# A change to a kernel

A Trainium2 kernel in raw Bass for eight cores. Each change is traced through the code before it is run; then its result is given, and at the end why.

## The inputs

From the reference program:

~~~python
kernel_name = 'mk_seq_postln_d1_jaxref_1024_b1b399'
~~~

The reference program's inputs, by name, type and shape, before any split over the cores:

~~~text
L0_attn_x: float32 [4, 4096, 1024]
L0_attn_ln1_g: float32 [1024]
L0_attn_ln1_b: float32 [1024]
L0_attn_wq: float32 [1024, 1024]
L0_attn_wk: float32 [1024, 1024]
L0_attn_wv: float32 [1024, 1024]
L0_attn_wo: float32 [1024, 1024]
L0_attn_bo: float32 [1024]
L0_attn_ln2_g: float32 [1024]
L0_attn_ln2_b: float32 [1024]
L0_attn_w_ff1: float32 [1024, 4096]
L0_attn_b_ff1: float32 [4096]
L0_attn_w_ff2: float32 [4096, 1024]
L0_attn_b_ff2: float32 [1024]
L0_attn_w_d: float32 [1024, 1024]
L0_attn_b_d: float32 [1024]
L0_ffn_w_gate: int32 [3072, 1024]
L0_ffn_w_up: int32 [3072, 1024]
L0_ffn_w_down: int32 [1024, 3072]
~~~

## The kernel

This version passes the check below. Parts that the changes do not touch are left out, as marked.

~~~python
import numpy as np
import ml_dtypes
from contextlib import ExitStack
import concourse.bass as bass
import concourse.mybir as mybir
from concourse.bass_utils import run_bass_kernel_spmd
F32 = mybir.dt.float32
BF16 = mybir.dt.bfloat16
I32 = mybir.dt.int32
AF = mybir.ActivationFunctionType
ALU = mybir.AluOpType
AX = mybir.AxisListType
BF = ml_dtypes.bfloat16
D = 1024
N = 4096
NOWN = 2048
EPS = 1e-5
S127 = float(np.float32(1.0 / 127.0))
KB = 1024
RSQ = float(0x5f3759df - 0x400000 - 2 ** 31)
class Signal:
    def __init__(self, nc, es, name, events, step=1):
        self.name = name
        self.sem = es.enter_context(nc.semaphore(name))
        self.step = step
        self.events = list(events)
        self.value = {k: step * (n + 1) for n, k in enumerate(self.events)}
# ... lines 28 to 32 left out
    def at(self, event):
        return self, self.value[event]
# ... lines 35 to 38 left out
    def wait_ge(self, sig, value):
        if self.passed.get(sig.name, 0) < value:
            self.passed[sig.name] = value
            self.e.wait_ge(sig.sem, value)
def build_nc():
    nc = bass.Bass("TRN2", target_bir_lowering=False)
    es = ExitStack()
# ... lines 46 to 53 left out
    wg_d = nc.dram_tensor("wgT", [3 * 128, 8192], BF16, kind="ExternalInput")
    wu_d = nc.dram_tensor("wuT", [3 * 128, 8192], BF16, kind="ExternalInput")
    wn_d = nc.dram_tensor("wdT", [3 * 128, 8192], BF16, kind="ExternalInput")
# ... lines 57 to 61 left out
    def at(name, cols, dtype, off):
        return nc.alloc_sbuf_tensor_at(name, [128, cols], dtype, offset=base + off)
    oR, oT, oS3, oS4, oS0, oS1, oS2, oG, oXA, oBI, oM = [
        k * KB for k in (0, 64, 96, 112, 128, 144, 160, 176, 192, 200, 204)]
    R = at("R", 16384, F32, oR)
    T = at("T", 16384, BF16, oT)
# ... lines 68 to 71 left out
    QT = at("QT", 16384, BF16, oS3)
    xsA = at("xsA", 8192, F32, oS3)
    xsB = at("xsB", 2048, F32, oS2 + 8 * KB)
    S = {k: at("S%d" % k, 8192, BF16, o)
         for k, o in ((0, oS0), (1, oS1), (2, oS2), (3, oS3), (4, oS4))}
    HT = [at("HT%d" % k, 4096, BF16, oG + 8 * KB * k) for k in range(2)]
    CT = at("CT", 2048, BF16, oXA)
    xh2 = at("xh2", 8192, BF16, oS0)
    GB = [at("GB%d" % k, 4096, BF16, oG + 8 * KB * k) for k in range(2)]
    qn = at("qn", 2048, BF16, oXA)
    Sbc = at("Sbc", 1024, F32, oXA + 4 * KB)
    xsD = at("xsD", 2048, F32, oXA)
    acc = at("acc", 1024, F32, oBI)
    BI = at("BI", 1024, F32, oBI)
    x2b = at("x2b", 3072, BF16, oS2)
# ... lines 87 to 92 stand in the diff
    qs = at("qs", 32, F32, oM + 1344)
    iv = at("iv", 16, F32, oM + 1472)
# ... lines 95 to 103 stand in the diff
    G1, G2, B2, BF1, B1, CEPS = 0, 8, 16, 24, 56, 64
    lcol = lambda L, k: ln[:, 24 * (L % 8) + k:24 * (L % 8) + k + 1]
    MU, VAR, NM, RS, SH, TMP = 12, 13, 14, 15, 16, 17
# ... lines 107 to 123 left out
    wk4 = S[0][:, :].rearrange("p (q c n) -> p q c n", q=4, c=8)
    gs = lambda c, hf: T[:, c * 2048 + hf * 1024:c * 2048 + hf * 1024 + 512]
    rrow = lambda i: R[:, i * 1024:(i + 1) * 1024]
    xd = lambda i: xsD[:, (i % 2) * 1024:(i % 2 + 1) * 1024]
    x2b_of = lambda i: x2b[:, (i % 3) * 1024:(i % 3 + 1) * 1024]
    x2T_of = lambda i: x2T[:, (i % 3) * 1024:(i % 3 + 1) * 1024]
# ... lines 130 to 135 stand in the diff
    qpair = lambda i: 1 if i < 28 else i % 2
    def gpair(g, c):
# ... lines 138 to 157 left out
    spair, wpair = {}, {}
    pk = 16
    for n in range(12):
        for t in range(4):
            pk += 1
            spair[n, t] = pk % 2
    for s in range(18):
        if s < 16:
            pk += 1
            spair[12 + s // 4, s % 4] = pk % 2
# ... lines 168 to 184 stand in the diff
        return Signal(nc, es, "d_" + name, events, 16)
    d_pv, d_ones, d_bo, d_bf2, d_bd = [dsig(k) for k in ("pv", "ones", "bo", "bf2", "bd")]
    d_xa = [dsig("xa%d" % k, (k, k + 8)) for k in range(8)]
    d_xb = [dsig("xb%d" % k, range(16 + k, 32, 2)) for k in range(2)]
    d_wk = [dsig("wk%d" % k) for k in range(4)]
# ... lines 190 to 198 stand in the diff
        [dsig("qt%d" % k, (26 + k,)) for k in range(2, 6)]
# ... lines 200 to 211 stand in the diff
    v_ht = sig("v_ht", [(j, c) for j in range(9) for c in range(4, 8)])
    v_hs = sig("v_hs", [(u, f) for u in range(3, 8) for f in range(4)])
# ... lines 214 to 217 left out
    v_gs = sig("v_gs", [(c, hf) for hf in range(2) for c in range(8)])
    v_bw = sig("v_bw", (0,))
# ... lines 220 to 236 stand in the diff
    a_ga = sig("a_ga", range(3))
# ... lines 238 to 244 stand in the diff
    a_ge = sig("a_ge", [(n, hc) for n in range(16) for hc in range(8)])
# ... lines 246 to 256 stand in the diff
    p_g = sig("p_g", [(g, c) for g in range(3) for c in range(8)])
    p_on = sig("p_on", (0,))
    p_gl = sig("p_gl", [(c, hf) for hf in range(2) for c in range(8)])
    p_bw = sig("p_bw", (0,))
    p_cx = sig("p_cx", range(4))
# ... lines 262 to 271 stand in the diff
        if u == 0:
# ... lines 273 to 280 left out
    def tensor_program(e):
        pe = Engine(e)
        free = {}
        def take(*banks):
            for b in banks:
                if b in free:
                    pe.wait_ge(*free[b])
        trb = [0]
        def transpose_tile(j):
            for hb in range(2):
# ... lines 291 to 296 left out
                for k in range(4):
                    c = 4 * hb + k
                    mm = e.transpose(pb[:, k * 128:(k + 1) * 128],
# ... lines 300 to 303 left out
        def k_quarter(i, q):
# ... lines 305 to 308 left out
            for c in range(8):
                pe.wait_ge(*ht_ready(i, c))
                mm = e.matmul(bank(b)[:, 0:256], htc(i, c), wk4[:, q, c, :],
# ... lines 312 to 431 left out
        def second(n, tile, ws, wt):
            pr = spair[n, tile]
            take(2 * pr, 2 * pr + 1)
            pe.wait_ge(*w_in(wt))
            for hc in range(8):
                pe.wait_ge(*(a_ge.at((n, hc)) if n < 16 else v_g.at((n - 16, hc))))
                for hf in range(2):
                    mm = e.matmul(
                        P[pr][:, hf * 512:(hf + 1) * 512],
                        GB[n % 2][:, hc * 512 + tile * 128:hc * 512 + tile * 128 + 128],
                        S[ws][:, hc * 1024 + hf * 512:hc * 1024 + hf * 512 + 512],
                        start=(hc == 0), stop=(hc == 7))
            mm.then_inc(*p_s((n, tile)))
            free[2 * pr] = free[2 * pr + 1] = v_r.at((n, tile))
        def wd_tile(i):
# ... lines 447 to 450 left out
            for c in range(8):
                for hf in range(2):
                    mm = e.matmul(
# ... lines 454 to 459 left out
        def gated(n, hc, sw, wt, done, freed):
            t = n % 4
            b = frot[fk[0] % 4]
            fk[0] += 1
            take(b)
            pe.wait_ge(*w_in(wt))
            for j in range(4 * t, 4 * t + 4):
                pe.wait_ge(*d_row[j].at("x3"))
            for c in range(8):
                mm = e.matmul(
                    bank(b), S[sw][:, c * 1024 + hc * 128:c * 1024 + hc * 128 + 128],
                    T[:, c * 2048 + t * 512:c * 2048 + t * 512 + 512],
# ... lines 472 to 487 stand in the diff
        k_quarter(0, 0)
# ... lines 489 to 513 left out
        for i in range(28, 32):
            q_tile(i)
            if i == 29:
# ... lines 517 to 519 left out
                for hf in range(2):
                    mm = e.matmul(P[2][:, hf * 512:(hf + 1) * 512], ones[:, :],
# ... lines 522 to 540 left out
        for hc in range(8):
            ff1(0, hc)
        for n in range(12):
            for hc in range(8):
                ff1(n + 1, hc)
            for tile in range(4):
                second(n, tile, s_f2[n // 4], "f2_%d" % (n // 4))
        for s in range(20):
            if s < 16:
                second(12 + s // 4, s % 4, s_f2[3], "f2_3")
            for k in range(2):
# ... lines 552 to 573 stand in the diff
            if L < 8:
                return
            if L - 8 < 32:
                ve.wait_ge(*a_rs.at(L - 8))
            elif L - 8 < 48:
                ve.wait_ge(*a_xh.at(L - 8 - 32))
            elif L - 8 < 64:
                ve.wait_ge(*a_xr.at(L - 8 - 48))
            else:
                ve.wait_ge(*a_y.at(L - 8 - 64))
        def ln_stats(L, src):
            o = 24 * (L % 8)
            ln_slot_free(L)
            e.bn_stats(ln[:, o:o + 6], src[:, 0:512])
            e.bn_stats(ln[:, o + 6:o + 12], src[:, 512:1024]).then_inc(*v_bn(L))
            ve.wait_ge(*v_bn.at(L))
            e.bn_aggr(ln[:, o + 12:o + 14], ln[:, o:o + 12]).then_inc(*v_ag(L))
        def newton(L):
            mu, v, h, y, z, sh = [lcol(L, k) for k in (MU, VAR, NM, RS, TMP, SH)]
            hi, yi = h.bitcast(I32), y.bitcast(I32)
            ve.wait_ge(*v_ag.at(L))
            e.tensor_scalar(h, v, EPS, 0.5, ALU.add, ALU.mult).then_inc(*v_nt((L, 0)))
            ve.wait_ge(*v_nt.at((L, 0)))
            e.tensor_scalar(yi, hi, 1, None, ALU.logical_shift_right).then_inc(*v_nt((L, 1)))
            ve.wait_ge(*v_nt.at((L, 1)))
            e.tensor_scalar(yi, yi, -1.0, RSQ, ALU.mult, ALU.add).then_inc(*v_nt((L, 2)))
            for k in range(3):
                ve.wait_ge(*v_nt.at((L, 2 + 2 * k)))
                e.tensor_scalar(z, y, h, y, ALU.mult, ALU.mult).then_inc(*v_nt((L, 3 + 2 * k)))
                ve.wait_ge(*v_nt.at((L, 3 + 2 * k)))
                e.tensor_scalar(y, z, -1.5, y, ALU.add, ALU.mult).then_inc(*v_nt((L, 4 + 2 * k)))
            ve.wait_ge(*v_nt.at((L, 8)))
            e.tensor_scalar(sh, mu, y, -1.0, ALU.mult, ALU.mult).then_inc(*v_nt((L, 9)))
# ... lines 607 to 693 left out
        def cw(h):
# ... lines 695 to 698 left out
            e.tensor_scalar(S[1][:, m * 1024:(m + 1) * 1024], P[cwpair[h][1]][:, :],
                            iv[:, m:m + 1], None, ALU.mult).then_inc(*v_cw(m))
        def neg_mean(L):
            ve.wait_ge(*v_ag.at(L))
            e.tensor_scalar(lcol(L, NM), lcol(L, MU), -1.0, None, ALU.mult).then_inc(*v_nm(L))
        def attn_ln(i):
            ve.wait_ge(*p_o.at(i))
            ve.wait_ge(*g_bo.at(i))
            e.tensor_tensor(rrow(i), P[opair(i)][:, :], rrow(i), ALU.add).then_inc(*v_o(i))
# ... lines 708 to 713 stand in the diff
            ve.wait_ge(*p_s.at((n, tile)))
            if n < 4:
                ve.wait_ge(*g_b2.at(i))
            elif 16 <= n < 20:
# ... lines 718 to 728 stand in the diff
            ve.wait_ge(*a_x2.at(i))
            e.tensor_tensor(rrow(i), P[wpair[i]][:, :], xd(i), ALU.add).then_inc(*v_u(i))
            ve.wait_ge(*v_u.at(i))
            ln_stats(48 + i, rrow(i))
            if i < 14:
                newton(48 + i)
        fk = [8]
        def gate_up(n, hc, b):
            dst = GB[n % 2][:, hc * 512:(hc + 1) * 512]
            src = dst if n == 0 else slh(8 * n + hc)
            ve.wait_ge(*a_si.at((n, hc)))
            ve.wait_ge(*p_up.at((n, hc)))
            if n > 0:
                ve.wait_ge(*p_s.at((16 + n - 2, 3)))
            e.scalar_tensor_tensor(dst, src, S127 * S127, bank(b),
                                   ALU.mult, ALU.mult).then_inc(*v_g((n, hc)))
        def last_tile():
            r15 = rrow(15)
# ... lines 747 to 754 stand in the diff
            ve.wait_ge(*v_lb.at(3))
            o = 24 * (78 % 8)
            e.bn_aggr(ln[:, o + 12:o + 14], l4[:, 0:24]).then_inc(*v_ag(78))
            r = rrow(14)[:, 0:512]
            ve.wait_ge(*a_t.at("sh"))
            e.tensor_scalar(r, r, l4[:, 28:29], l4[:, 29:30],
                            ALU.mult, ALU.add).then_inc(*v_end(14))
            ve.wait_ge(*a_rs.at(78))
            for k in range(2):
                r = r15[:, k * 512:(k + 1) * 512]
                e.tensor_scalar(r, r, lcol(78, MU), lcol(78, RS),
                                ALU.subtract, ALU.mult).then_inc(*v_end("y%d" % k))
# ... lines 767 to 832 left out
        for s in range(20):
            if s < 16:
                second(12 + s // 4, s % 4)
            else:
                for k in range(2):
                    gate_up(0, 2 * (s - 16) + k, frot[fk[0] % 4])
                    fk[0] += 1
                if s in (17, 18):
# ... lines 841 to 863 stand in the diff
            ac.wait_ge(*v_ag.at(L))
            ac.wait_ge(*d_pv.at(0))
            e.activation(lcol(L, TMP), lcol(L, VAR), AF.Ln,
                         bias=pcol(CEPS, 0)).then_inc(*a_ln(L))
            ac.wait_ge(*a_ln.at(L))
            e.activation(lcol(L, RS), lcol(L, TMP), AF.Exp, scale=-0.5).then_inc(*a_rs(L))
        def shift(L):
            ac.wait_ge(*a_rs.at(L))
            ac.wait_ge(*v_nm.at(L))
            e.activation(lcol(L, SH), lcol(L, NM), AF.Identity,
                         scale=lcol(L, RS)).then_inc(*a_sh(L))
# ... lines 875 to 890 left out
        def exp_quarter(i, q):
# ... lines 892 to 894 left out
            e.activation(er(i)[:, q * 256:(q + 1) * 256], bank(b)[:, 0:256], AF.Exp,
                         scale=0.25).then_inc(*a_ex((i, q)))
# ... lines 897 to 902 left out
        def g_first(c):
            ac.wait_ge(*p_g.at((0, c)))
            e.activation(Ga[:, c * 1024:(c + 1) * 1024], P[gpair(0, c)][:, :], AF.Identity,
                         scale=pcol(G1, c)).then_inc(*a_ga(c))
# ... lines 907 to 938 left out
        def scale_h2(k, c):
# ... lines 940 to 942 left out
            e.activation(r, r, AF.Identity, bias=pcol(B2, c),
                         scale=pcol(G2, c)).then_inc(*a_h2((k, c)))
# ... lines 945 to 961 left out
        def x3_act(i):
# ... lines 963 to 966 left out
            e.activation(x3b_of(i), rrow(i), AF.Identity, bias=lcol(L, SH),
                         scale=lcol(L, RS)).then_inc(*a_x3(i))
            ac.wait_ge(*a_x3.at(i))
            e.activation(rrow(i), rrow(i), AF.Identity, bias=lcol(L, SH),
                         scale=lcol(L, RS)).then_inc(*a_xr(i))
        def silu(n, hc, b):
            ac.wait_ge(*p_gt.at((n, hc)))
            if n == 0:
                ac.wait_ge(*p_s.at((14, 3)))
                dst = GB[0][:, hc * 512:(hc + 1) * 512]
            else:
                dst = slh(8 * n + hc)
                if 8 * n + hc >= 10:
# ... lines 980 to 989 stand in the diff
                ac.wait_ge(*a_sh.at(L))
            e.activation(rrow(i), rrow(i), AF.Identity, bias=lcol(L, SH),
                         scale=lcol(L, RS)).then_inc(*a_y(i))
# ... lines 993 to 999 stand in the diff
            e.activation(junk[:, :], r, AF.Square, bias=nm, accum_out=s2).then_inc(*a_t("sq"))
            ac.wait_ge(*a_t.at("sq"))
            e.activation(lv, s2, AF.Ln, bias=pcol(CEPS, 0),
                         scale=1.0 / 1024.0).then_inc(*a_t("lv"))
            ac.wait_ge(*a_t.at("lv"))
            e.activation(rs, lv, AF.Exp, scale=-0.5).then_inc(*a_t("rs"))
            ac.wait_ge(*a_t.at("rs"))
            e.activation(sh, nm, AF.Identity, scale=rs).then_inc(*a_t("sh"))
        def last_tile():
            L = 78
            ac.wait_ge(*v_ag.at(L))
            e.activation(lcol(L, TMP), lcol(L, VAR), AF.Ln,
                         bias=pcol(CEPS, 0)).then_inc(*a_ln(L))
            ac.wait_ge(*a_ln.at(L))
            e.activation(lcol(L, RS), lcol(L, TMP), AF.Exp, scale=-0.5).then_inc(*a_rs(L))
            r = rrow(14)[:, 512:1024]
            ac.wait_ge(*a_t.at("sh"))
            e.activation(r, r, AF.Identity, bias=l4[:, 29:30],
                         scale=l4[:, 28:29]).then_inc(*a_t("y"))
            ac.wait_ge(*a_t.at("y"))
            e.dma_start(y_d[14 * 128:15 * 128, 512:1024], r).then_inc(*d_y2(0))
# ... lines 1021 to 1062 left out
        for hc in range(8):
# ... lines 1064 to 1070 left out
        for s in range(20):
# ... lines 1072 to 1078 left out
            elif s < 16:
                for k in range(2):
                    silu(0, 2 * (s - 12) + k, frot[fk[0] % 4])
# ... lines 1082 to 1096 stand in the diff
        gp = Engine(e)
        summed = [0]
        def sums(upto, i):
            while summed[0] < upto:
                k = summed[0]
                gp.wait_ge(*exps(i))
                gp.wait_ge(*exps(k))
                if k == 0:
                    e.tensor_copy(acc[:, :], er(0)).then_inc(*g_ac(0))
                else:
                    gp.wait_ge(*g_ac.at(k - 1))
                    e.tensor_tensor(acc[:, :], acc[:, :], er(k), ALU.add).then_inc(*g_ac(k))
                summed[0] += 1
        def add_bo(i):
            gp.wait_ge(*d_row[i].at("xc"))
            gp.wait_ge(*d_bo.at(0))
            e.tensor_tensor(rrow(i), rrow(i), BI[:, :], ALU.add).then_inc(*g_bo(i))
        def add_bff2(i):
            gp.wait_ge(*d_bf2.at(0))
            gp.wait_ge(*a_xh.at(i))
            e.tensor_tensor(rrow(i), rrow(i), BI[:, :], ALU.add).then_inc(*g_b2(i))
        def add_bd(i):
            gp.wait_ge(*d_xd[i % 2].at(i))
            gp.wait_ge(*d_bd.at(0))
# ... lines 1121 to 1126 stand in the diff
            e.dma_start(S[0][:, q * 2048:(q + 1) * 2048],
                        wk_d[:, q * 2048:(q + 1) * 2048]).then_inc(*d_wk[q](0))
        gp.wait_ge(*x_turn(15).at(15))
        load(1, wq_d, 0, "wq")
        for i in range(12, 32):
            sums(min(2 * (i - 11), i + 1), i)
        gp.wait_ge(*p_k.at(31))
        load(0, wv_d, 0, "wv")
        gp.wait_ge(*p_g.at((2, 7)))
        gp.wait_ge(*v_xn.at(31))
# ... lines 1137 to 1160 left out
        gp.wait_ge(*p_f1.at((7, 7)))
        load(3, f2_d, 3, "f2_3")
        gp.wait_ge(*p_s.at((7, 3)))
        load(4, wd_d, 0, "wd")
        gp.wait_ge(*p_f1.at((11, 7)))
        load(0, wg_d, 0, "wg0")
        for i in range(12):
            add_bd(i)
        gp.wait_ge(*p_f1.at((15, 7)))
        load(1, wu_d, 0, "wu0")
        for i in range(12, 16):
# ... lines 1172 to 1177 stand in the diff
            e.dma_start(xs(j), x_d[j * 128:(j + 1) * 128, :]).then_inc(*x_in(j)(j))
        def turn_x(j):
            u, t4 = j // 4, j % 4
            dst = HT[u % 2][:, :].rearrange("p (c n) -> p c n", c=8)[:, :, t4 * 128:(t4 + 1) * 128]
            sp.wait_ge(*v_xn.at(j))
            sp.wait_ge(*ht_done(u - 2))
            e.dma_start_transpose(dst, xh(j)).then_inc(*x_turn(j)(j))
        def turn_q(i):
            i0 = i - 16
            dst = QT[:, :].rearrange("p (m n) -> p m n", m=8)[:, :, i0 * 128:(i0 + 1) * 128]
# ... lines 1188 to 1198 left out
        def turn_x2(i):
            sp.wait_ge(*a_x2.at(i))
            if i >= 3:
                sp.wait_ge(*p_w.at(i - 3))
            else:
                sp.wait_ge(*p_s.at((11, 3)))
            e.dma_start_transpose(x2T_of(i).rearrange("p (c n) -> p c n", c=8),
                                  x2b_of(i)).then_inc(*d_x2[i % 3](i))
        def turn_x3(i):
# ... lines 1208 to 1215 stand in the diff
        load_x(0)
        load_x(1)
        sp.wait_ge(*x_in(0).at(0))
        load_x(2)
        for j in (3, 4, 5):
            sp.wait_ge(*d_wk[j - 3].at(0))
            load_x(j)
        sp.wait_ge(*x_in(4).at(4))
        load_x(6)
        sp.wait_ge(*d_wk[3].at(0))
# ... lines 1226 to 1263 left out
        sp.wait_ge(*g_b2.at(15))
# ... lines 1265 to 1267 left out
        for s in range(20):
# ... lines 1269 to 1271 left out
                turn_x3(s - 4)
# ... lines 1273 to 1291 stand in the diff
            sp.wait_ge(*v_end.at("y%d" % k))
            e.dma_start(y_d[15 * 128:16 * 128, k * 512:(k + 1) * 512],
                        rrow(15)[:, k * 512:(k + 1) * 512]).then_inc(*d_y((15, k)))
        sp.wait_ge(*d_y.at((15, 1)))
        sp.wait_ge(*d_y2.at(0))
        sp.wait_ge(*d_y3.at(0))
# ... lines 1298 to 1336 left out
    for core in range(8):
# ... lines 1338 to 1349 left out
    for core in range(8):
# ... lines 1351 to 1353 left out
~~~

## The check

Each version is built for the chip and then run in the instruction-level simulator with its race detector on. The run must end, and the outputs must be finite and agree with the reference within bounds. A version can fail by a data race, a semaphore race, a deadlock, NaN or inf, wrong values, a read of memory that it has not written, or a refusal by the build. The simulator fills memory that was never written with NaN and refuses most reads of bytes that still belong to an earlier tile.

## Change 1, to the kernel above

~~~diff
--- before.py
+++ after.py
@@ -87,6 +87,15 @@
     x2T = at("x2T", 3072, BF16, oS2 + 6 * KB)
     x3b = at("x3b", 2048, BF16, oS2 + 12 * KB)
     junk = at("junk", 1024, BF16, oS2)
+    TX = at("TX", 6144, BF16, oS2)
+    TY = at("TY", 4096, BF16, oS3 + 8 * KB)
+    qc = at("qc", 1024, F32, oS2 + 12 * KB)
+    ED = at("ED", 1024, F32, oS0)
+    CC = at("CC", 1024, F32, oS0 + 4 * KB)
+    WX = at("WX", 6144, BF16, oXA)
+    WG = [at("WG%d" % k, 4096, BF16, o) for k, o in enumerate((oS4, oS1))]
+    WU = [at("WU%d" % k, 4096, BF16, o + 8 * KB) for k, o in enumerate((oS4, oS1))]
+    WN = [at("WN%d" % k, 4096, BF16, o) for k, o in enumerate((oS0 + 8 * KB, oS3))]
     pv = at("pv", 130, F32, oM)
     b1b = at("b1b", 8, BF16, oM + 544)
     ln = at("ln", 192, F32, oM + 576)
@@ -95,9 +104,10 @@
     l4 = at("l4", 30, F32, oM + 1344)
     ones = at("ones", 128, F32, oM + 1536)
     sl = at("sl", 1024, BF16, oM + 1536)
-    P = [es.enter_context(nc.psum_tensor("P%d" % k, [128, 1024], F32)) for k in range(4)]
-    def bank(b):
-        return P[b // 2][:, (b % 2) * 512:(b % 2) * 512 + 512]
+    PS = es.enter_context(nc.psum_tensor("PS", [128, 4096], F32))
+    P = [PS[:, k * 1024:(k + 1) * 1024] for k in range(4)]
+    def bank(b, k=1):
+        return PS[:, b * 512:(b + k) * 512]
     ident = pv[:, 66:130].bitcast(BF16)
     b1col = lambda c: b1b[:, c:c + 1]
     pcol = lambda o, c: pv[:, o + c:o + c + 1]
@@ -130,6 +140,39 @@
     x3b_of = lambda i: x3b[:, (i % 2) * 1024:(i % 2 + 1) * 1024]
     slh = lambda k: sl[:, (k % 2) * 512:(k % 2) * 512 + 512]
     Tcol = lambda i: T[:, :].rearrange("p (c n) -> p c n", c=8)[:, :, i * 128:(i + 1) * 128]
+    UNITS = [(k, k // 4, k % 4) for k in range(8)]
+    PRODS = [(k, q, m) for k in range(8) for q in range(2) for m in range(2)]
+    bM1, bM3, bM4, bM5, bM2, bM7, bM6 = 2, 3, 4, 5, 6, 6, 7
+    def tok(p, j, l):
+        o = p * 1024 + l * 512
+        return T[:, :].rearrange("p (c n) -> p c n", c=8)[:, 4 * j:4 * j + 4, o:o + 512]
+    def tsum(p, x):
+        s = TX[:, (x - 1) * 2048:x * 2048] if p == 0 or x == 2 else \
+            TY[:, (x // 2) * 2048:(x // 2 + 1) * 2048]
+        return s.rearrange("p (c n) -> p c n", c=4)
+    def wblk(k, m, q, i, j):
+        o = i * 256 + q * 128
+        return (WG, WU)[m][k % 2][:, :].rearrange("p (c n) -> p c n", c=8)[
+            :, 4 * j:4 * j + 4, o:o + 128]
+    def wsum(m, q, x):
+        o = ((q * 2 + m) * 3 + x - 1) * 512
+        return WX[:, o:o + 512].rearrange("p (c n) -> p c n", c=4)
+    def gview(k):
+        return GB[k % 2][:, :].rearrange("p (i q l n) -> p i q l n", i=2, q=2, l=2)
+    def gtile(k, hc, t):
+        i, l = hc // 2, t // 4
+        return gview(k)[:, i, hc % 2, l ^ i, (t % 4) * 128:(t % 4) * 128 + 128]
+    two = lambda a: a.rearrange("p (x n) -> p x n", x=2)
+    TAIL = [4, 5, 0, 1, 2, 3, 6]
+    LASTB = (7, 4, 0, 1)
+    tpair = {4: 5, 5: 0, 0: 2, 1: 5, 2: 0, 3: 2, 6: 5}
+    def fillers(k, q, m):
+        n = 4 * q // 2 + m
+        if k == 0:
+            return [("b", 19, n)], []
+        if k == 7:
+            return [("u", 6, n)], []
+        return [("u", k - 1, 2 * n)], [("u", k - 1, 2 * n + 1)]
     KQ = [(0, 0), (1, 0), (0, 1), (1, 1), (2, 0), (2, 1), (0, 2), (1, 2), (2, 2),
           (3, 0), (3, 1), (3, 2), (0, 3), (1, 3), (2, 3), (3, 3)]
     kpair = lambda i: i % 2 if i < 8 or i >= 28 else (3 if 11 <= i < 16 and i % 2 == 1 else 0)
@@ -168,17 +211,14 @@
         if s >= 2:
             pk += 1
             wpair[s - 2] = pk % 2
-    for n in range(12):
+    for n in range(4):
         for t in range(4):
             pk += 1
-            spair[16 + n, t] = pk % 2
+            spair[16 + n, t] = pk % 2 if n < 3 else 0
     arot, frot = [6, 7, 4, 5, 0, 1], [4, 5, 6, 7]
     fbank = lambda n, hc: arot[hc % 6] if n == 0 else frot[hc % 4]
     s_f1 = [2, 3, 0, 1]
     s_f2 = [1, 4, 2, 3]
-    s_g = [0, 4, 1]
-    s_u = [1, 2, 3]
-    s_n = [3, 0, 4]
     def sig(name, events):
         return Signal(nc, es, name, events)
     def dsig(name, events=(0,)):
@@ -190,9 +230,10 @@
     d_S = [dsig("S%d" % k, ev) for k, ev in enumerate((
         ("wv", "f1_2", "wg0"), ("wq", "f2_0", "f1_3", "wu0"), ("wo", "f1_0", "f2_2"),
         ("f1_1", "f2_3", "wn0"), ("f2_1", "wd")))]
-    d_U = [dsig("U%d" % k, ev) for k, ev in enumerate((
-        ("wn1",), ("wg2",), ("wu1",), ("wu2",), ("wg1", "wn2")))]
-    w_in = lambda name: [d for d in d_S + d_U if name in d.value][0].at(name)
+    w_in = lambda name: [d for d in d_S if name in d.value][0].at(name)
+    d_ug = [dsig("ug%d" % b, range(b, 8, 2)) for b in range(2)]
+    d_uu = [dsig("uu%d" % b, range(b, 8, 2)) for b in range(2)]
+    d_un = [dsig("un%d" % b, range(b, 8, 2)) for b in range(2)]
     d_xu = {k: dsig("xu%d" % k, (8 + k,)) for k in (2, 3)}
     d_xt = [dsig("xt%d" % k, range(12 + k, 32, 4)) for k in range(4)]
     d_qt = [dsig("qt%d" % k, range(16 + k, 28, 2)) for k in range(2)] + \
@@ -200,12 +241,13 @@
     d_row = [dsig("row%d" % i, ("xc", "h2", "x3")) for i in range(16)]
     d_xd = [dsig("xd%d" % k, range(k, 16, 2)) for k in range(2)]
     d_x2 = [dsig("x2t%d" % k, range(k, 16, 3)) for k in range(3)]
-    d_y = dsig("y", list(range(14)) + [(15, 0), (15, 1)])
+    d_y = dsig("y", list(range(8)) + [8 + t for t in TAIL[:6]] + [(15, 0), (15, 1)])
     d_y2, d_y3 = dsig("y2"), dsig("y3")
     x_in = lambda j: (d_xa[j % 8] if j < 16 else d_xb[j % 2])
     x_turn = lambda j: (d_xt[j % 4] if j >= 12 else d_xu[j % 4])
     q_turn = lambda i: (d_qt[i % 2] if i < 28 else d_qt[i - 26])
-    LNS = list(range(79))
+    LTAIL = [72 + t for t in TAIL[:6]]
+    LNS = list(range(72)) + LTAIL + [78]
     v_bn, v_ag = sig("v_bn", LNS), sig("v_ag", LNS)
     v_xn = sig("v_xn", range(32))
     v_b1 = sig("v_b1", (0,))
@@ -220,17 +262,24 @@
     v_ct = sig("v_ct", range(8))
     v_cw = sig("v_cw", (1, 3, 5, 7))
     v_o = sig("v_o", range(16))
-    v_nm = sig("v_nm", list(range(32, 48)) + list(range(72, 78)))
+    v_nm = sig("v_nm", list(range(32, 48)) + LTAIL)
     v_h2 = sig("v_h2", range(4, 8))
-    v_r = sig("v_r", [(n, t) for n in range(28) for t in range(4) if (n, t) != (27, 3)])
+    v_r = sig("v_r", [(n, t) for n in range(19) for t in range(4)] +
+              [f[1:] if f[0] == "b" else f for u in PRODS for fs in fillers(*u) for f in fs] +
+              [("u", 7, t) for t in TAIL])
+    p_s_order = v_r.events
     v_u = sig("v_u", range(16))
-    v_nt = sig("v_nt", [(L, k) for L in list(range(48, 72)) for k in range(10)])
-    v_g = sig("v_g", [(n, hc) for n in range(12) for hc in range(8)])
+    v_nt = sig("v_nt", [(L, k) for L in range(48, 64) for k in range(10)])
+    v_g = sig("v_g", [(n, hc) for n in range(4) for hc in range(8)])
+    v_m = sig("v_m", [u + (x,) for u in PRODS for x in "DCSF"])
+    v_y = sig("v_y", (0,))
+    v_t = sig("v_t", [(0, x) for x in (1, 2, 3, 12, 21)] + [(1, x) for x in (1, 3, 21, 2, 12)])
+    v_nb = sig("v_nb", [(b, x) for b in range(2) for x in range(13)])
     v_end = sig("v_end", [14, "y0", "y1"])
     v_lt = sig("v_lt", range(4))
     v_lb = sig("v_lb", range(4))
-    a_ln, a_rs = sig("a_ln", list(range(48)) + list(range(72, 79))), \
-        sig("a_rs", list(range(48)) + list(range(72, 79)))
+    a_ln, a_rs = sig("a_ln", list(range(48)) + LTAIL + [78]), \
+        sig("a_rs", list(range(48)) + LTAIL + [78])
     a_ht = sig("a_ht", [(j, c) for j in range(9) for c in range(4)] +
                [(j, c) for j in (9, 10, 11) for c in range(8)])
     a_ex = sig("a_ex", KQ + list(range(4, 32)))
@@ -238,7 +287,7 @@
     a_qe = sig("a_qe", range(16, 32))
     a_sb = sig("a_sb", (0,))
     a_cw = sig("a_cw", (0, 2, 4, 6))
-    a_sh = sig("a_sh", list(range(32, 48)) + list(range(72, 78)))
+    a_sh = sig("a_sh", list(range(32, 48)) + LTAIL)
     a_xh = sig("a_xh", range(16))
     a_h2 = sig("a_h2", [(0, c) for c in range(8)] + [(1, c) for c in range(4)] +
                [(k, c) for k in (2, 3) for c in range(8)])
@@ -246,11 +295,17 @@
     a_x2 = sig("a_x2", range(16))
     a_x3 = sig("a_x3", range(16))
     a_xr = sig("a_xr", range(16))
-    a_si = sig("a_si", [(n, hc) for n in range(12) for hc in range(8)])
-    a_y = sig("a_y", range(14))
+    a_si = sig("a_si", [(n, hc) for n in range(4) for hc in range(8)])
+    a_q = sig("a_q", PRODS)
+    a_m = sig("a_m", [(k, q, x) for k in range(8) for q in range(2) for x in range(2)])
+    a_y = sig("a_y", list(range(8)) + [8 + t for t in TAIL[:6]])
     a_t = sig("a_t", ["nm", "sq", "lv", "rs", "sh", "y"])
     g_ac = sig("g_ac", range(32))
     g_bo, g_b2, g_xd = sig("g_bo", range(16)), sig("g_b2", range(16)), sig("g_xd", range(16))
+    g_ws = sig("g_ws", PRODS)
+    g_w = sig("g_w", PRODS)
+    g_m = sig("g_m", [(k, q, x) for k in range(8) for q in range(2) for x in range(2)
+                      if (k, q, x) != (7, 1, 1)])
     p_tt = sig("p_tt", [(j, hb) for j in range(10) for hb in range(2)])
     p_kq, p_k = sig("p_kq", KQ), sig("p_k", range(4, 32))
     p_q = sig("p_q", range(16, 32))
@@ -262,10 +317,11 @@
     p_cw = sig("p_cw", range(8))
     p_o = sig("p_o", range(16))
     p_f1 = sig("p_f1", [(n, hc) for n in range(16) for hc in range(8)])
-    p_s = sig("p_s", [(n, t) for n in range(28) for t in range(4) if (n, t) != (27, 3)])
+    p_s = sig("p_s", p_s_order)
     p_w = sig("p_w", range(16))
-    p_gt = sig("p_gt", [(n, hc) for n in range(12) for hc in range(8)])
-    p_up = sig("p_up", [(n, hc) for n in range(12) for hc in range(8)])
+    p_gt = sig("p_gt", [(n, hc) for n in range(4) for hc in range(8)])
+    p_up = sig("p_up", [(n, hc) for n in range(4) for hc in range(8)])
+    p_m = sig("p_m", [u + (x,) for u in PRODS for x in "Q136"])
     p_lt = sig("p_lt", range(4))
     exps = lambda j: a_ex.at((j, 3) if j < 4 else j)
     def ht_done(u):
@@ -472,16 +528,79 @@
                     start=(c == 0), stop=(c == 7))
             mm.then_inc(*done((n, hc)))
             free[b] = freed.at((n, hc))
+        def prod(b, lhs, rhs, start=True, stop=True):
+            for c in range(4):
+                mm = e.matmul(bank(b), lhs[:, c, :], rhs[:, c, :],
+                              start=start and c == 0, stop=stop and c == 3)
+            return mm
+        def down(f):
+            if f[0] == "b":
+                second(f[1], f[2], 3, "wn0")
+                return
+            k, t = f[1], f[2]
+            take(0, 1)
+            pe.wait_ge(*d_un[k % 2].at(k))
+            hidden_ready(k)
+            for hc in range(4):
+                for hf in range(2):
+                    mm = e.matmul(bank(hf), gtile(k, hc, t),
+                                  WN[k % 2][:, hc * 1024 + hf * 512:hc * 1024 + hf * 512 + 512],
+                                  start=(hc == 0), stop=(hc == 3))
+            mm.then_inc(*p_s(f))
+            free[0] = free[1] = v_r.at(f)
+        def quad(k, q, m):
+            p, u = k // 4, (k, q, m)
+            A = lambda i, j: wblk(k, m, q, i, j)
+            behind3, behind6 = fillers(k, q, m)
+            pe.wait_ge(*g_w.at(u))
+            take(bM5)
+            prod(bM5, wsum(m, q, 3), tok(p, 1, 1))
+            take(bM2)
+            prod(bM2, wsum(m, q, 2), tok(p, 0, 0)).then_inc(*p_m(u + ("Q",)))
+            take(bM4)
+            pe.wait_ge(*v_t.at((p, 21)))
+            prod(bM4, A(1, 1), tok(p, 1, 0))
+            take(bM1)
+            pe.wait_ge(*v_t.at((p, 1)))
+            prod(bM1, wsum(m, q, 1), tsum(p, 1)).then_inc(*p_m(u + ("1",)))
+            take(bM3)
+            pe.wait_ge(*v_t.at((p, 12)))
+            prod(bM3, A(0, 0), tok(p, 0, 1)).then_inc(*p_m(u + ("3",)))
+            for f in behind3:
+                down(f)
+            take(bM6)
+            pe.wait_ge(*a_q.at(u))
+            pe.wait_ge(*v_t.at((p, 3)))
+            prod(bM7, A(0, 1), tsum(p, 3))
+            pe.wait_ge(*v_t.at((p, 2)))
+            prod(bM6, A(1, 0), tsum(p, 2)).then_inc(*p_m(u + ("6",)))
+            for f in behind6:
+                down(f)
+            free[bM5] = a_q.at(u)
+            free[bM4] = v_m.at(u + ("C",))
+            free[bM1] = free[bM3] = v_m.at(u + ("S",))
+            free[bM7] = free[bM6] = v_m.at(u + ("F",))
+        def hidden_ready(k):
+            pe.wait_ge(*g_m.at((k, 1, 1) if k < 7 else (7, 1, 0)))
+            if k == 7:
+                pe.wait_ge(*v_y.at(0))
+        def tail_half(k, t, b, first, last):
+            pe.wait_ge(*d_un[k % 2].at(k))
+            hidden_ready(k)
+            for hc in range(4):
+                for hf in range(2):
+                    mm = e.matmul(bank(b + hf), gtile(k, hc, t),
+                                  WN[k % 2][:, hc * 1024 + hf * 512:hc * 1024 + hf * 512 + 512],
+                                  start=first and hc == 0, stop=last and hc == 3)
+            return mm
         def last_tile():
-            for k in range(4):
-                b = 4 + k
+            for k, b in enumerate(LASTB):
                 take(b)
-                pe.wait_ge(*w_in("wn2"))
-                for hc in range(8):
-                    pe.wait_ge(*v_g.at((11, hc)))
+                for j in range(8):
+                    u, hc = 6 + j // 4, j % 4
                     w = hc * 1024 + k * 256
-                    mm = e.matmul(bank(b)[:, 0:256], GB[1][:, hc * 512 + 384:hc * 512 + 512],
-                                  S[s_n[2]][:, w:w + 256], start=(hc == 0), stop=(hc == 7))
+                    mm = e.matmul(bank(b)[:, 0:256], gtile(u, hc, 7), WN[u % 2][:, w:w + 256],
+                                  start=(j == 0), stop=(j == 7))
                 mm.then_inc(*p_lt(k))
         transpose_tile(0)
         transpose_tile(1)
@@ -552,22 +671,33 @@
                 if s < 12:
                     ff1(13 + s // 4, 2 * (s % 4) + k)
                 elif s < 16:
-                    gated(0, 2 * (s - 12) + k, s_g[0], "wg0", p_gt, a_si)
+                    gated(0, 2 * (s - 12) + k, 0, "wg0", p_gt, a_si)
                 else:
-                    gated(0, 2 * (s - 16) + k, s_u[0], "wu0", p_up, v_g)
+                    gated(0, 2 * (s - 16) + k, 1, "wu0", p_up, v_g)
             if 2 <= s < 18:
                 wd_tile(s - 2)
-        for n in range(12):
-            if n < 11:
-                r = (n + 1) // 4
-                for hc in range(8):
-                    gated(n + 1, hc, s_g[r], "wg%d" % r, p_gt, a_si)
-                    gated(n + 1, hc, s_u[r], "wu%d" % r, p_up, v_g)
+        for n in range(3):
+            for hc in range(8):
+                gated(n + 1, hc, 0, "wg0", p_gt, a_si)
+                gated(n + 1, hc, 1, "wu0", p_up, v_g)
             for tile in range(4):
-                if n == 11 and tile == 3:
-                    last_tile()
-                else:
-                    second(16 + n, tile, s_n[n // 4], "wn%d" % (n // 4))
+                second(16 + n, tile, 3, "wn0")
+        for u in PRODS:
+            quad(*u)
+        for t in TAIL[:2]:
+            b = tpair[t]
+            take(b, b + 1)
+            tail_half(6, t, b, True, False)
+        for t in TAIL:
+            b = tpair[t]
+            if t == 6:
+                take(b, b + 1)
+                tail_half(6, t, b, True, False)
+            elif t < 4:
+                take(b, b + 1)
+            tail_half(7, t, b, t < 4, True).then_inc(*p_s(("u", 7, t)))
+            free[b] = free[b + 1] = v_r.at(("u", 7, t))
+        last_tile()
     def vector_program(e):
         ve = Engine(e)
         def ln_slot_free(L):
@@ -708,6 +838,91 @@
             ve.wait_ge(*v_o.at(i))
             ln_stats(32 + i, rrow(i))
             neg_mean(32 + i)
+        def down(f):
+            if f[0] == "b":
+                second(f[1], f[2])
+                return
+            k, t = f[1], f[2]
+            i, b = 8 * (k // 4) + t, tpair[t] if k == 7 else 0
+            ve.wait_ge(*p_s.at(f))
+            if k in (0, 4):
+                ve.wait_ge(*v_r.at((16 + i // 4, i % 4)))
+            elif k == 7 and t >= 4:
+                ve.wait_ge(*v_r.at(("u", 5, t)))
+            else:
+                ve.wait_ge(*v_r.at(("u", k - 1, t)))
+            if (k, t) == (7, 6):
+                e.scalar_tensor_tensor(rrow(i), bank(b, 2), S127 * S127, rrow(i), ALU.mult,
+                                       ALU.add, accum_out=l4[:, 24:25]).then_inc(*v_r(f))
+            else:
+                e.scalar_tensor_tensor(rrow(i), bank(b, 2), S127 * S127, rrow(i), ALU.mult,
+                                       ALU.add).then_inc(*v_r(f))
+        def quad(k, q, m):
+            u = (k, q, m)
+            behind3, behind6 = fillers(k, q, m)
+            ve.wait_ge(*p_m.at(u + ("1",)))
+            ve.wait_ge(*a_q.at(u))
+            if m:
+                ve.wait_ge(*a_m.at((k, q, 1)))
+            elif (k, q) != (0, 0):
+                ve.wait_ge(*g_m.at((k - 1 + q, 1 - q, 1)))
+            e.tensor_tensor(ED[:, 0:512], bank(bM4), qc[:, 0:512], ALU.subtract)
+            e.tensor_tensor(ED[:, 512:1024], bank(bM1), qc[:, 512:1024],
+                            ALU.subtract).then_inc(*v_m(u + ("D",)))
+            ve.wait_ge(*p_m.at(u + ("3",)))
+            if m:
+                ve.wait_ge(*a_m.at((k, q, 0)))
+            elif (k, q) != (0, 0):
+                ve.wait_ge(*g_m.at((k - 1 + q, 1 - q, 0)))
+            e.tensor_tensor(CC[:, :], bank(bM3, 2), qc[:, :], ALU.add).then_inc(*v_m(u + ("C",)))
+            ve.wait_ge(*v_m.at(u + ("D",)))
+            e.tensor_tensor(ED[:, :], ED[:, :], bank(bM1, 2), ALU.add).then_inc(*v_m(u + ("S",)))
+            for f in behind3:
+                down(f)
+            ve.wait_ge(*p_m.at(u + ("6",)))
+            ve.wait_ge(*v_m.at(u + ("S",)))
+            e.tensor_tensor(ED[:, :], ED[:, :], bank(bM7, 2), ALU.add).then_inc(*v_m(u + ("F",)))
+            if u == (7, 1, 1):
+                gv = gview(7)[:, :, 1, 0, :]
+                ve.wait_ge(*v_m.at(u + ("F",)))
+                e.tensor_tensor(gv, gv, two(ED[:, :]), ALU.mult).then_inc(*v_y(0))
+            for f in behind6:
+                down(f)
+        def token_sum(p, x):
+            B = lambda j, l: tok(p, j, l)
+            out, in0, in1, op = {
+                1: (tsum(p, 1), B(0, 0), B(1, 1), ALU.add),
+                2: (tsum(p, 2), B(0, 0), B(0, 1), ALU.add),
+                3: (tsum(p, 3), B(1, 0), B(1, 1), ALU.add),
+                12: (B(0, 1), B(0, 1), B(1, 1), ALU.subtract),
+                21: (B(1, 0), B(1, 0), B(0, 0), ALU.subtract)}[x]
+            e.tensor_tensor(out, in0, in1, op).then_inc(*v_t((p, x)))
+        def newton4(g):
+            o = 96 * g
+            cols = ln[:, o:o + 96].rearrange("p (t s) -> p t s", t=4)
+            mu, v, h, y, z, sh = [cols[:, :, k] for k in (MU, VAR, NM, RS, TMP, SH)]
+            step = [0]
+            def ready():
+                ve.wait_ge(*v_nb.at((g, step[0])))
+                step[0] += 1
+            ve.wait_ge(*v_ag.at(67 + 4 * g))
+            e.tensor_scalar(h, v, EPS, 0.5, ALU.add, ALU.mult).then_inc(*v_nb((g, 0)))
+            ready()
+            e.tensor_scalar(y.bitcast(I32), h.bitcast(I32), 1, None,
+                            ALU.logical_shift_right).then_inc(*v_nb((g, 1)))
+            ready()
+            e.tensor_scalar(y.bitcast(I32), y.bitcast(I32), -1.0, RSQ,
+                            ALU.mult, ALU.add).then_inc(*v_nb((g, 2)))
+            for r in range(3):
+                ready()
+                e.tensor_tensor(z, y, h, ALU.mult).then_inc(*v_nb((g, 3 + 3 * r)))
+                ready()
+                e.tensor_tensor(z, z, y, ALU.mult).then_inc(*v_nb((g, 4 + 3 * r)))
+                ready()
+                e.scalar_tensor_tensor(y, z, -1.5, y, ALU.add,
+                                       ALU.mult).then_inc(*v_nb((g, 5 + 3 * r)))
+            ready()
+            e.scalar_tensor_tensor(sh, mu, -1.0, y, ALU.mult, ALU.mult).then_inc(*v_nb((g, 12)))
         def second(n, tile):
             i = 4 * (n % 4) + tile
             src = P[spair[n, tile]][:, :]
@@ -718,11 +933,7 @@
                 ve.wait_ge(*a_xr.at(i))
             else:
                 ve.wait_ge(*v_r.at((n - 4, tile)))
-            if (n, tile) == (27, 2):
-                e.scalar_tensor_tensor(rrow(i), src, 1.0, rrow(i), ALU.mult, ALU.add,
-                                       accum_out=l4[:, 24:25]).then_inc(*v_r((n, tile)))
-            else:
-                e.tensor_tensor(rrow(i), rrow(i), src, ALU.add).then_inc(*v_r((n, tile)))
+            e.tensor_tensor(rrow(i), rrow(i), src, ALU.add).then_inc(*v_r((n, tile)))
         def w_out(i):
             ve.wait_ge(*p_w.at(i))
             ve.wait_ge(*g_xd.at(i))
@@ -747,8 +958,9 @@
             for k in range(4):
                 r = r15[:, k * 256:(k + 1) * 256]
                 ve.wait_ge(*p_lt.at(k))
-                ve.wait_ge(*v_r.at((23, 3)))
-                e.tensor_tensor(r, r, bank(4 + k)[:, 0:256], ALU.add).then_inc(*v_lt(k))
+                ve.wait_ge(*v_r.at(("u", 5, 7)))
+                e.scalar_tensor_tensor(r, bank(LASTB[k])[:, 0:256], S127 * S127, r,
+                                       ALU.mult, ALU.add).then_inc(*v_lt(k))
                 ve.wait_ge(*v_lt.at(k))
                 e.bn_stats(l4[:, 6 * k:6 * k + 6], r).then_inc(*v_lb(k))
             ln_slot_free(78)
@@ -841,23 +1053,43 @@
                     newton(48 + s - 3)
             if 2 <= s < 18:
                 w_out(s - 2)
-        for n in range(12):
-            if n < 11:
-                for hc in range(8):
-                    gate_up(n + 1, hc, frot[(2 * hc + 1) % 4])
-                    if n in (9, 10) and hc < 4:
-                        newton(64 + 4 * (n - 9) + hc)
+        for n in range(3):
+            for hc in range(8):
+                gate_up(n + 1, hc, frot[(2 * hc + 1) % 4])
+                if n == 1 and hc == 3:
+                    ve.wait_ge(*p_up.at((1, 7)))
+                    ve.wait_ge(*p_w.at(15))
+                    ve.wait_ge(*d_row[14].at("x3"))
+                    ve.wait_ge(*d_row[15].at("x3"))
+                    for x in (1, 2, 3, 12, 21):
+                        token_sum(0, x)
             for tile in range(4):
-                i = 4 * (n % 4) + tile
-                if n == 11 and tile == 3:
-                    last_tile()
-                    continue
                 second(16 + n, tile)
-                if n >= 8 and i < 14:
-                    ve.wait_ge(*v_r.at((16 + n, tile)))
-                    ln_stats(64 + i, rrow(i))
-                    if i >= 8:
-                        neg_mean(64 + i)
+        for k, q, m in PRODS:
+            quad(k, q, m)
+            n = 2 * q + m
+            if k == 2 and n:
+                ve.wait_ge(*p_up.at((3, 7)))
+                ve.wait_ge(*p_s.at((19, 3)))
+                token_sum(1, (1, 3, 21)[n - 1])
+            if k == 3 and n == 3:
+                ve.wait_ge(*p_m.at((3, 1, 1, "6")))
+                token_sum(1, 2)
+                token_sum(1, 12)
+            if k in (5, 6):
+                i = 4 * (k - 5) + n
+                ve.wait_ge(*v_r.at(("u", 3, i)))
+                ln_stats(64 + i, rrow(i))
+                if n == 3:
+                    newton4(k - 5)
+        for t in TAIL:
+            down(("u", 7, t))
+            if t < 6:
+                L = 72 + t
+                ve.wait_ge(*v_r.at(("u", 7, t)))
+                ln_stats(L, rrow(8 + t))
+                neg_mean(L)
+        last_tile()
     def scalar_program(e):
         ac = Engine(e)
         def rstd(L):
@@ -980,10 +1212,29 @@
                     k = 8 * n + hc - 2
                     ac.wait_ge(*v_g.at((k // 8, k % 8)))
             e.activation(dst, bank(b), AF.Silu, scale=S127).then_inc(*a_si((n, hc)))
+        def quad(k, q, m):
+            u = (k, q, m)
+            ac.wait_ge(*p_m.at(u + ("Q",)))
+            if u != (0, 0, 0):
+                before = PRODS[PRODS.index(u) - 1]
+                ac.wait_ge(*v_m.at(before + ("C",)))
+            else:
+                ac.wait_ge(*d_row[15].at("x3"))
+            e.activation(qc[:, :], bank(bM5, 2), AF.Identity).then_inc(*a_q(u))
+            if m:
+                return
+            gv = gview(k)[:, :, q]
+            ac.wait_ge(*v_m.at(u + ("C",)))
+            ac.wait_ge(*p_s.at(("u", k - 2, 7) if k >= 2 else (18 + k, 3)))
+            e.activation(gv[:, :, 1, :], two(CC[:, :]), AF.Silu,
+                         scale=S127).then_inc(*a_m((k, q, 0)))
+            ac.wait_ge(*v_m.at(u + ("F",)))
+            e.activation(gv[:, :, 0, :], two(ED[:, :]), AF.Silu,
+                         scale=S127).then_inc(*a_m((k, q, 1)))
         def norm_out(i):
             L = 64 + i
             if i < 8:
-                ac.wait_ge(*v_nt.at((L, 9)))
+                ac.wait_ge(*v_nb.at((i // 4, 12)))
             else:
                 rstd(L)
                 shift(L)
@@ -993,7 +1244,7 @@
         def stats_14():
             r = rrow(14)
             s1, nm, s2, lv, rs, sh = [l4[:, 24 + k:25 + k] for k in range(6)]
-            ac.wait_ge(*v_r.at((27, 2)))
+            ac.wait_ge(*v_r.at(("u", 7, 6)))
             e.activation(nm, s1, AF.Identity, scale=-1.0 / 1024.0).then_inc(*a_t("nm"))
             ac.wait_ge(*a_t.at("nm"))
             ac.wait_ge(*d_row[15].at("x3"))
@@ -1082,15 +1333,15 @@
                     fk[0] += 1
             if s in (17, 18):
                 x3_act(s - 3)
-        for n in range(12):
-            if n < 11:
-                for hc in range(8):
-                    silu(n + 1, hc, frot[(2 * hc) % 4])
-                    if n in (9, 10) and 1 <= hc <= 4:
-                        norm_out(4 * (n - 9) + hc - 1)
-            if n >= 10:
-                for tile in range(4 if n == 10 else 2):
-                    norm_out(4 * (n - 8) + tile)
+        for n in range(3):
+            for hc in range(8):
+                silu(n + 1, hc, frot[(2 * hc) % 4])
+        for k, q, m in PRODS:
+            quad(k, q, m)
+            if k in (6, 7):
+                norm_out(4 * (k - 6) + 2 * q + m)
+        for t in TAIL[:6]:
+            norm_out(8 + t)
         stats_14()
         last_tile()
     def gpsimd_program(e):
@@ -1121,6 +1372,23 @@
             e.tensor_tensor(xd(i), xd(i), BI[:, :], ALU.add).then_inc(*g_xd(i))
         def load(slot, src, row, name):
             e.dma_start(S[slot][:, :], src[row * 128:(row + 1) * 128, :]).then_inc(*d_S[slot](name))
+        def hidden(k, q, x):
+            gv = gview(k)[:, :, q, 1 - x, :]
+            gp.wait_ge(*a_m.at((k, q, x)))
+            gp.wait_ge(*v_m.at((k, q, 1, "CF"[x])))
+            e.tensor_tensor(gv, gv, two((CC, ED)[x][:, :]), ALU.mult).then_inc(*g_m((k, q, x)))
+        def weight_sums(k, q, m):
+            u = (k, q, m)
+            A = lambda i, j: wblk(k, m, q, i, j)
+            gp.wait_ge(*(d_ug, d_uu)[m][k % 2].at(k))
+            if k:
+                gp.wait_ge(*p_m.at((k - 1, q, m, "1")))
+            e.tensor_tensor(wsum(m, q, 3), A(0, 0), A(0, 1), ALU.add)
+            e.tensor_tensor(wsum(m, q, 2), A(1, 0), A(1, 1), ALU.add)
+            e.tensor_tensor(wsum(m, q, 1), A(0, 0), A(1, 1), ALU.add).then_inc(*g_ws(u))
+            gp.wait_ge(*g_ws.at(u))
+            e.tensor_tensor(A(0, 1), A(0, 1), A(1, 1), ALU.subtract)
+            e.tensor_tensor(A(1, 0), A(1, 0), A(0, 0), ALU.subtract).then_inc(*g_w(u))
         for q in range(4):
             if q:
                 gp.wait_ge(*x_in(q).at(q))
@@ -1172,6 +1440,17 @@
             add_bd(i)
         gp.wait_ge(*p_s.at((15, 3)))
         load(3, wn_d, 0, "wn0")
+        gp.wait_ge(*v_u.at(15))
+        for u in PRODS[:4]:
+            weight_sums(*u)
+        for k in range(8):
+            for q in range(2):
+                hidden(k, q, 0)
+                if (k, q) != (7, 1):
+                    hidden(k, q, 1)
+                if k < 7:
+                    weight_sums(k + 1, q, 0)
+                    weight_sums(k + 1, q, 1)
     def sync_program(e):
         sp = Engine(e)
         def load_x(j):
@@ -1208,8 +1487,16 @@
             sp.wait_ge(*a_x3.at(i))
             sp.wait_ge(*p_f1.at((12 + i // 4, 7)))
             e.dma_start_transpose(Tcol(i), x3b_of(i)).then_inc(*d_row[i]("x3"))
-        def load(slot, src, row, name):
-            e.dma_start(S[slot][:, :], src[row * 128:(row + 1) * 128, :]).then_inc(*d_U[slot](name))
+        def load_gate_up(k):
+            r, h = 1 + (k % 4) // 2, 512 * (k % 2)
+            for src, dst, done in ((wg_d, WG, d_ug), (wu_d, WU, d_uu)):
+                rows = src[r * 128:(r + 1) * 128, :].rearrange("p (c n) -> p c n", c=8)
+                e.dma_start(dst[k % 2][:, :].rearrange("p (c n) -> p c n", c=8),
+                            rows[:, :, h:h + 512]).then_inc(*done[k % 2](k))
+        def load_down(k):
+            r, h = 1 + (k % 4) // 2, 4096 * (k % 2)
+            e.dma_start(WN[k % 2][:, :],
+                        wn_d[r * 128:(r + 1) * 128, h:h + 4096]).then_inc(*d_un[k % 2](k))
         def store(i):
             sp.wait_ge(*a_y.at(i))
             e.dma_start(y_d[i * 128:(i + 1) * 128, :], rrow(i)).then_inc(*d_y(i))
@@ -1273,19 +1560,21 @@
             if 2 <= s < 16:
                 load_xd(s)
         sp.wait_ge(*p_w.at(15))
-        load(4, wg_d, 1, "wg1")
-        sp.wait_ge(*d_row[14].at("x3"))
-        sp.wait_ge(*d_row[15].at("x3"))
-        load(2, wu_d, 1, "wu1")
+        load_gate_up(0)
         sp.wait_ge(*p_up.at((3, 7)))
-        load(0, wn_d, 1, "wn1")
-        load(1, wg_d, 2, "wg2")
-        sp.wait_ge(*p_s.at((19, 3)))
-        load(3, wu_d, 2, "wu2")
-        sp.wait_ge(*p_up.at((7, 7)))
-        load(4, wn_d, 2, "wn2")
-        for i in range(14):
-            store(i)
+        load_gate_up(1)
+        load_down(0)
+        for k in range(7):
+            sp.wait_ge(*p_s.at(("u", k - 1, 7) if k else (19, 3)))
+            load_down(k + 1)
+            if k < 6:
+                sp.wait_ge(*p_m.at((k, 1, 1, "6")))
+                load_gate_up(k + 2)
+            if k >= 5:
+                for i in range(4 * (k - 5), 4 * (k - 4)):
+                    store(i)
+        for t in TAIL[:6]:
+            store(8 + t)
         sp.wait_ge(*v_end.at(14))
         e.dma_start(y_d[14 * 128:15 * 128, 0:512], rrow(14)[:, 0:512]).then_inc(*d_y3(0))
         for k in range(2):
~~~

### Trace

1. Hunks in order.
- Buffers: TX, TY, qc, ED, CC, WX, WG, WU, WN alias slots S0–S4, XA and BI.
- PSUM: one tensor PS; `bank(b, k)` may span two banks.
- Helpers: `tok`, `tsum`, `wblk`, `wsum`, `gview`, `gtile`, `fillers`, TAIL, LASTB.
- `spair` for n=19 becomes 0; S tables and d_U are removed.
- Signals: d_ug, d_uu, d_un, v_m, v_t, v_nb, v_y, a_q, a_m, g_ws, g_w, g_m, p_m; v_r, p_s, LNS and d_y are reordered.
- Tensor: `quad`, `down`, `tail_half`, `last_tile`.
- Vector: `quad`, `token_sum`, `newton4`. Scalar: `quad`, `norm_out`. GpSimd: `hidden`, `weight_sums`. Sync: unit loads and stores.

2. Is the algebra right? M5=(A00+A01)B11, M2=(A10+A11)B00, M4=A11(B10−B00), M1=(A00+A11)(B00+B11), M3=A00(B01−B11), M7=(A01−A11)(B10+B11), M6=(A10−A00)(B00+B01). `bank(5,2)` gives qc=[M5,M2]. ED=[M4−M5, M1−M2], plus `bank(2,2)`=[M1,M3], plus `bank(6,2)`=[M7,M6], which gives C00 and C11. CC=`bank(3,2)`=[M3,M4]+qc gives C01 and C10. These are Strassen's seven products, with correct signs.

3. Do hidden tiles land where they are read? CC goes to slot l=1: C01 at i=0 and C10 at i=1. ED goes to slot 0. `l ^ i` reads C10 (i=1, l=0) from slot 1 and C11 from slot 0. `wblk` column `i * 256 + q * 128` is chunk 2i+q, and `gtile` uses i=hc//2, q=hc%2. Correct. The down scale S127*S127 moves to the vector add, while silu keeps `scale=S127`. Consistent.

4. Memory, in KB. ED 128–132, CC 132–136, WN0 136–144 (S0); WN1 96–104 and TY 104–112 (S3); WG0/WU0 112–128 (S4); WG1/WU1 144–160 (S1); TX 160–172 and qc 172–176 (S2); WX 192–204 over xsD and BI. No two live new buffers overlap.
S4 held wd: `load_gate_up(0)` follows `p_w.at(15)`. S0 and S1 held wg0/wu0: their loads follow `p_up.at((3, 7))`. S3 held wn0: `load_down(1)` and `token_sum(1, …)` follow `p_s.at((19, 3))`. WX follows `v_u.at(15)`, which itself needs g_xd(15), so the BI reads are over.

5. Does qc overwrite x3b slot 0 (row 14) while its transpose reads it? Scalar waits only for `d_row[15].at("x3")`, but also for p_m Q. The tensor queue passed rows 12–15 x3 in `gated(3, …)` before that. Closed by order through p_m.

6. T edited in place. `token_sum(0, …)` runs after gate_up(2,3), with `p_up.at((1, 7))`; p=0 is columns 0–1023, read only by gated n=0,1. Order 1,2,3,12,21: the sums read B01 and B10 before 12 and 21 replace them. TX overlays x2b/x2T, released by `p_w.at(15)`.
For p=1 the order is 1,3,21 at k=2, then 2,12 after `p_m.at((3, 1, 1, "6"))`, since tsum(1,2) reuses TX slot 1 that M6 of p=0 reads. v_t lists 1,3,21,2,12, which is the issue order.

7. Banks. M2 and M7 share bank 6: M7 waits `a_q.at(u)`, after Scalar copied M2. D reads banks 4 and 2 while the tensor queue may write bank 3: different banks. C reads 3,4 after p_m "3", S reads 2,3, F reads 6,7. Next-quad frees are 5←a_q, 4←C (after D in vector order), 2,3←S, 6,7←F. Fillers use only 0,1, freed by v_r. No PSUM collision.

8. ED and CC reuse. For m=1, D waits `a_m.at((k, q, 1))` and C waits `a_m.at((k, q, 0))`. For m=0, `g_m.at((k - 1 + q, 1 - q, 1))` gives (k−1,1,1) at q=0 and (k,0,1) at q=1; both are issued. Only (7,1,1) is absent from g_m: the vector engine does it itself into v_y, and `hidden_ready(7)` waits for v_y.

9. Can the engines lock? Quad (k,0,0) needs g_w(k,0,0), issued in GpSimd's trip k−1 after hidden(k−1,0,1), which needs F of (k−1,0,1). The fillers of quad k need g_m(k−1,1,1), behind weight_sums(k,0,1); that needs p_m(k−1,0,1,"1") and the loads. All are earlier. Scalar's wait for F(u) needs p_m "6", which needs a_q(u), already issued.

10. Loads. Sync trip k waits p_s(u,k−1,7), then loads WN[(k+1)%2], last read by unit k−1; then p_m(k,1,1,"6") releases WG/WU for unit k+2. GpSimd's reads are ordered by g_w into that product. At k=5 load_gate_up(7) precedes store(0..3), which wait for trip-6 norms; trip 6 does not need load_down(7). Each d_ug and d_un value is consumed before its next increment is issued, so no two DMAs share an in-flight count.

11. Weight sums. wsum slots number 12 of 512, filling 6144. The old readers M5, M2, M1 end by p_m(k−1,q,m,"1"). The in-place subtractions wait g_ws. These are partition-local, so the Trainium skill's warning about different GpSimd cores does not bite. If weights are integers to 127, sums to 254 stay exact in bf16.

12. GB reuse: Scalar waits p_s(u,k−2,7), or (18,3) and (19,3) for k=0,1. GB[0] was last read by second(18) and GB[1] by second(19). Correct.

13. Down order. Fillers: k=0 gives (19,0..3); k=1..6 give units 0..5, tiles 0..7; k=7 gives unit 6, tiles 0..3. The tail fuses unit 6 and 7 for t=4,5,6, and `last_tile` for t=7. R adds wait u,5,t for t≥4 and u,6,t for t<4. v_r and p_s share this order.
Tail banks: t=4 in 5,6; 5 in 0,1; 0 in 2,3; 1 in 5,6; 2 in 0,1; 3 in 2,3; 6 in 5,6; last in 7,4,0,1. Each is preceded by `take`; bank 0 waits v_r(u,7,2).

14. Norms. Tiles 0–7 are final at unit 3, whose fillers run at k=4; stats run at k=5,6. `newton4(g)` spans slots 4g..4g+3 (96 columns); its 13 steps wait 0..11 in turn, and three sign flips match the old routine. Tail L is 76,77,72..75, matching LTAIL; `ln_slot_free(76)` waits a_y(4), done at k=7.

15. Operands. Each vector op has at most one PSUM input, GpSimd touches SBUF only, and each new matmul writes 512 or 256 columns of one bank. P entries become slices; left-out lines that use P cannot be checked.

16. No fault is found. The riskiest access is M7 overwriting bank 6 while M2 is being copied, closed by `pe.wait_ge(*a_q.at(u))`. Residual risk is the bf16 rounding of the token sums against an unseen bound. The forecast is a pass.

Verdict before the run: it passes the check (chance of passing: 86 in 100).

### Result

The version passed the check. It also gave the right result on a Trainium2 chip.

## Why change 1 passed

A near version failed with a data race:

~~~text
RaceCondition: Single-core race (core 0)
READ(GB1_62) without proper synchronization with prior op WRITE(GB1_62) which is Pool instruction #294, but this READ is only synchronized with Pool instructions through #293.
Prior Instruction I-11818 :  PL TensorTensor out=[dt.bfloat16@GB1_62_set+1536:[[4096, 128], [2048, 2], [1, 512]]] in=[dt.bfloat16@GB1_62_set+1536:[[4096, 128], [2048, 2], [1, 512]], dt.float32@CC_76_set:[[1024, 128], [1, 1024]]] op=AluOpType.mult  update:S[g_m]++1
[cut]
~~~

From that version to this one:

~~~diff
--- before.py
+++ after.py
@@ -582,5 +582,7 @@
             free[bM7] = free[bM6] = v_m.at(u + ("F",))
         def hidden_ready(k):
-            pe.wait_ge(*(g_m.at((k, 1, 1)) if k < 7 else v_y.at(0)))
+            pe.wait_ge(*g_m.at((k, 1, 1) if k < 7 else (7, 1, 0)))
+            if k == 7:
+                pe.wait_ge(*v_y.at(0))
         def tail_half(k, t, b, first, last):
             pe.wait_ge(*d_un[k % 2].at(k))
~~~

The easiest place to break is the last hidden product of unit 7, because two engines finish it. For `(7, 1)` GpSimd runs `hidden(k, q, 0)`, which multiplies slot 1 by `CC` and posts g_m for (7,1,0). The vector engine multiplies slot 0 by `ED` and posts `v_y(0)`. Nothing before `v_y` waits for that GpSimd product: the vector path waits for GpSimd only as far as `g_m` of (7,0,1).

The near version had the tensor engine wait, for `k == 7`, on `v_y.at(0)` alone. Its message names the Pool multiply into GB1 at +1536 with `CC_76`. In `gview` the strides are 2048, 1024 and 512 for i, q and l, so +1536 is q=1, l=1: that very product. The reader was ordered only through Pool instruction #293, one short of #294. The reader is likely a matmul through `gtile`; the message does not print it.

This version waits both: `pe.wait_ge(*g_m.at((k, 1, 1) if k < 7 else (7, 1, 0)))` and then `v_y`. The rule comes from the message: a read must be ordered after that write. `last_tile` has no such wait but follows `tail_half` on the tensor queue.

The trace in hindsight. Step 8 came nearest, but it closed only half: it says "`hidden_ready(7)` waits for v_y" and never names the `(7, 1, 0)` wait, whose absence failed the near version. Step 16 ranked bank 6 as riskiest; no run shown tests that.

Step 6, "read only by gated n=0,1", is false: the quads with k=0 to 3 also read columns 0–1023 through `tok(0, …)`. Step 10, "Sync trip k waits p_s(u,k−1,7)", is false for trip 0, which waits `(19, 3)`. Neither changes the verdict.

The pass settles the doubts over bf16 rounding and the sliced `P` entries. Step 11 guessed integer weights; step 15 left unprinted uses of `P` open.

To carry over. When the parts of one buffer are finished by two engines and the last part moves to another engine, check that the reader waits on each engine's last write, not only on the newest signal, unless something before that signal waits for the other engine's last write.
